# A change to a kernel

A Trainium2 kernel in Tile. Each change is traced through the code before it is run; then its result is given, and at the end why.

## The inputs

From the reference program:

~~~python
kernel_name = 'mk_gnn_preln_d1_gnn_r16_673c24'
~~~

The reference program's inputs, by name, type and shape:

~~~text
x: float32 [1024, 512]
src: int32 [16384]
dst: int32 [16384]
L0_gnn_cond: float32 [16, 256, 512]
L0_gnn_bn_w: float32 [512]
L0_gnn_bn_b: float32 [512]
L0_gnn_gcn_in_w: float32 [512, 512]
L0_gnn_gcn_in_b: float32 [512]
L0_gnn_gcn_out_w: float32 [512, 512]
L0_gnn_gcn_out_b: float32 [512]
L0_gnn_Wq: float32 [4, 512, 512]
L0_gnn_Wk: float32 [4, 512, 512]
L0_gnn_Wv: float32 [4, 512, 512]
L0_gnn_Wo: float32 [4, 512, 512]
L0_gnn_ln2_w: float32 [4, 512]
L0_gnn_ln2_b: float32 [4, 512]
L0_gnn_ln3_w: float32 [4, 512]
L0_gnn_ln3_b: float32 [4, 512]
L0_gnn_geglu_w: float32 [4, 512, 4096]
L0_gnn_geglu_b: float32 [4, 4096]
L0_gnn_ffo_w: float32 [4, 2048, 512]
L0_gnn_ffo_b: float32 [4, 512]
~~~

## The kernel

This version passes the check below. Parts that the changes do not touch are left out, as marked.

~~~python
from contextlib import ExitStack, contextmanager, nullcontext
import concourse.bass as bass
import concourse.tile as tile
from concourse import mybir
from concourse.masks import make_identity
from concourse._compat import with_exitstack
F32 = mybir.dt.float32
F16 = mybir.dt.float16
BF16 = mybir.dt.bfloat16
F32R = mybir.dt.float32r
I32 = mybir.dt.int32
AF = mybir.ActivationFunctionType
OP = mybir.AluOpType
AX = mybir.AxisListType
P = 128
# ... lines 16 to 46 left out
):
# ... lines 48 to 52 left out
    L = Wq.shape[0]
# ... lines 54 to 56 left out
    NB = N // P
    KC = D // P
# ... lines 59 to 65 left out
    const = ctx.enter_context(tc.tile_pool(name="const", bufs=1))
    slots = ctx.enter_context(tc.tile_pool(name="slots", bufs=36))
    work = ctx.enter_context(tc.tile_pool(name="work", bufs=10))
    hpool = ctx.enter_context(tc.tile_pool(name="hpool", bufs=1))
    rows = ctx.enter_context(tc.tile_pool(name="rows", bufs=1))
    small = ctx.enter_context(tc.tile_pool(name="small", bufs=4))
    dram = ctx.enter_context(tc.tile_pool(name="dram", bufs=1, space=bass.MemoryType.DRAM))
    psum = ctx.enter_context(tc.tile_pool(name="psum", bufs=8, space=bass.MemoryType.PSUM))
    @contextmanager
    def waiting_for(ins, engine):
        traced = nc.cur_bb.bb.instructions
        n = len(traced)
        yield
        for i in traced[n:]:
            if i.engine == engine:
                tc.add_manual_dep(i, ins.ins.name, mybir.DependencyInfo(
                    mybir.DependencyClass.Sync, mybir.DependencyReason.DATA))
    @contextmanager
    def in_order(engine):
        traced = nc.cur_bb.bb.instructions
        n = len(traced)
        before = next((i for i in reversed(traced) if i.engine == engine), None)
        yield
        for i in traced[n:]:
            if i.engine == engine:
                if before is not None:
                    tc.add_manual_dep(i, before.name, mybir.DependencyInfo(
                        mybir.DependencyClass.NoSync, mybir.DependencyReason.DATA))
                before = i
    def bank(name):
        return psum.tile([P, 512], F32, tag="bank", name=name)
    def t512(name, dtype=F32):
        return work.tile([P, 512], dtype, tag="t512", name=name)
    def slot(name):
        return slots.tile([P, 2, 512], F32, tag="slot", name=name)
    def slots_of(n, name):
        return [slot(f"{name}_{i}") for i in range(n)]
    def load_w(w2d, name):
        w = slots_of(2, name)
        for i in range(2):
            load_w.last = nc.sync.dma_start(
# ... lines 107 to 112 left out
            t, bass.AP(tensor=vec.tensor, offset=vec.offset + offset, ap=[[0, P], [1, D]])
        )
        return t
    def four(t):
        return t.rearrange("p (a b) -> p a b", a=4)
    def rsqrt(var, name, eps=0.0):
# ... lines 119 to 125 stand in the diff
        nc.vector.tensor_scalar(y.bitcast(I32), v.bitcast(I32), -0.5, RSQRT_SEED, OP.mult, OP.add)
        for i in range(3):
            a = t("a")
            nc.vector.scalar_tensor_tensor(a, y, -0.5, v, OP.mult, OP.mult)
            b = t("b")
            nc.vector.tensor_tensor(b, a, y, OP.mult)
# ... lines 132 to 135 left out
    def moments_into(mv, xts, name):
        for i, xt in enumerate(xts):
            st = small.tile([P, 6], F32, tag="st", name=f"st_{name}_{i}")
            nc.vector.bn_stats(st, xt)
            nc.vector.bn_aggr(mv[:, 2 * i:2 * i + 2], st)
    def deviations(mv, name):
        return rsqrt(mv.rearrange("p (n c) -> p n c", c=2)[:, :, 1], name, EPS)
    def moments(xts, name, kept=None):
        mv = kept
        if mv is None:
            n = len(xts)
            mv = small.tile([P, 2 * n], F32, tag=f"mv{n}", name=f"mv_{name}", bufs=2)
        moments_into(mv, xts, name)
        return mv, deviations(mv, name)
    def scaled(xts, mv, rstd, name, to=None):
        xns = []
        for i, xt in enumerate(xts):
            xn = to[i] if to else t512(f"xn_{name}_{i}")
            scaled.last = nc.vector.tensor_scalar(xn, xt, mv[:, 2 * i:2 * i + 1],
                                                  rstd[:, i:i + 1], OP.subtract, OP.mult)
            xns.append(xn)
        return xns
    def normalised(xts, name):
        return scaled(xts, *moments(xts, name), name)
    def transposed(t, name, each=lambda ins: ins):
        pt = bank(f"tr_{name}")
        for k in range(4):
            transposed.last = each(nc.tensor.transpose(pt[:, k * P:(k + 1) * P],
# ... lines 164 to 196 left out
    def turn_cond(g, by=(0, 1), each=lambda ins: ins):
        t = slots_of(2, f"ct_0_{g}")
        for i, ctile in enumerate(raw_conds.pop(g)):
            pt = four(transposed(ctile, f"cond_{g}_{i}", each))
            for k in range(2):
                to, of = t[k][:, :, i * P:(i + 1) * P], pt[:, 2 * k:2 * k + 2, :]
                if by[k]:
                    nc.vector.tensor_copy(to, of)
                else:
                    nc.scalar.copy(to, of)
        raw_x[0, g] = t
    raw_conds, raw_x = {}, {}
    def fetch_cond(g):
        if g < NG:
            raw_conds[g] = [t512(f"cond_{g}_{i}") for i in range(2 * MB)]
            for i, ctile in enumerate(raw_conds[g]):
# ... lines 213 to 219 left out
    def load_cond(l, g):
        if g < NG:
            raw_x[l, g] = slots_of(2, f"ct_{l}_{g}")
# ... lines 223 to 228 left out
    def multiply(to, left, right, cols_of, start, each=lambda ins: ins):
        for n, (l0, l1, r0, r1) in enumerate(cols_of):
# ... lines 231 to 238 left out
    def left_parts(x, name):
        parts = [slots_of(2, f"{n}_{name}") for n in ("ah", "al", "as")]
# ... lines 241 to 247 left out
    def right_parts(x, name, room=None):
        parts = [slots_of(len(x), f"{n}_{name}") for n in ("bh", "bl", "bs")]
        for i, (h, l, s, x) in enumerate(zip(*parts, x)):
# ... lines 251 to 263 left out
    def split_cond(l, g):
        if g < NG:
            if l == 0:
                save_cond(g)
            conds[g] = left_parts(raw_x.pop((l, g)), f"c_{l}_{g}")
    conds = {}
    def plain(to, left, c, right, of=range(KC)):
# ... lines 271 to 273 left out
    class Twelve:
        def __init__(self, name, left, c, right, to, by):
            self.name, self.left, self.c, self.right = name, left, c, right
            self.to, self.by = to, by
        def multiply(self, which, start, stop):
            left, right = self.left[which], self.right[which]
            for k in range(KC):
                pin(nc.tensor.matmul(self.bank,
                                     twelve_bits(left[k // 2])[:, k % 2,
                                                               self.c * P:(self.c + 1) * P],
                                     twelve_bits(right[k // 2])[:, k % 2, :],
                                     start=start and k == 0, stop=stop and k == KC - 1,
                                     skip_group_check=True))
        def begin(self):
            self.bank = bank(self.name)
            self.multiply(0, True, False)
            self.multiply(1, False, True)
            nc.scalar.mul(self.bank, self.bank, 1.0 + TINY)
# ... lines 292 to 300 stand in the diff
            if i:
                units[i - 1].end()
# ... lines 303 to 315 stand in the diff
    gp = graph.enter_context(tc.tile_pool(name="graph", bufs=1))
    edges_i = gp.tile([ET, 2, P], I32, name="edges_i")
    nc.sync.dma_start(edges_i[:, 0, :], src.rearrange("(t p) -> t p", p=P))
    nc.scalar.dma_start(edges_i[:, 1, :], dst.rearrange("(t p) -> t p", p=P))
    xs = slots_of(NB // 2, "x")
    xb = [xs[nb // 2][:, nb % 2, :] for nb in range(NB)]
    for nb in range(NB):
# ... lines 323 to 331 left out
    ids = gp.tile([P, N], F16, name="ids")
    tid = gp.tile([P, 1], I32, name="tid")
    nc.gpsimd.iota(tid, pattern=[[0, 1]], base=0, channel_multiplier=1)
    n_cols = cols.shape[1]
    prow = gp.tile([n_cols, P], F32, name="prow")
    at = 0
# ... lines 338 to 343 left out
    grow = gp.tile([P, P], F32, name="grow")
# ... lines 345 to 348 left out
    edges_f = gp.tile([ET, 3, P], F32, name="edges_f")
    nc.vector.tensor_copy(edges_f[:, 2, :], edges_i[:, 1, :])
    first = gp.tile([P, 2], F32, name="first")
# ... lines 352 to 354 left out
    part_i = gp.tile([ET, 2, P], I32, name="part_i")
    nc.vector.tensor_scalar(part_i[:, 0, :], edges_i[:, 0, :], P - 1, None, OP.bitwise_and)
    nc.vector.tensor_scalar(part_i[:, 1, :], edges_i[:, 0, :], 7, None, OP.logical_shift_right)
    high = gp.tile([ET, P], F32, name="high")
# ... lines 359 to 363 left out
    ends = gp.tile([P, 2], F32, name="ends")
    nc.vector.tensor_reduce(ends[:, 0:1], edges_f[:, 2, :], AX.X, OP.min)
    nc.vector.tensor_reduce(ends[:, 1:2], edges_f[:, 2, :], AX.X, OP.max)
    outside = gp.tile([P, 2], F32, name="outside")
    nc.vector.tensor_tensor(outside[:, 0:1], ends[:, 0:1], first[:, 0:1], OP.is_lt)
    outside_last = nc.vector.tensor_tensor(outside[:, 1:2], ends[:, 1:2], first[:, 1:2], OP.is_ge)
    pe = bank("edges")
    for i in range(2):
        nc.tensor.transpose(pe[:, i * P:(i + 1) * P], edges_f[:, i, :], ident)
    pout = bank("outside")
    nc.tensor.matmul(pout[:1, :2], ones, outside, start=True, stop=True)
    pc = bank("pc")
    nc.tensor.transpose(pc[:, :n_cols], prow, ident[:n_cols, :n_cols])
    pg = bank("pg")
    nc.tensor.transpose(pg[:, :P], grow, ident)
    edges_t = gp.tile([P, 2, ET], F32, name="edges_t")
    nc.scalar.copy(edges_t, pe[:, :2 * P].rearrange("p (a b) -> p a b", a=2))
    low_t, key_t = edges_t[:, 0, :], edges_t[:, 1, :]
    minus_low = gp.tile([P, ET], F32, name="minus_low")
    nc.scalar.mul(minus_low, pe[:, :P], -1.0)
    n_out = gp.tile([1, 2], F32, name="n_out")
    nc.vector.tensor_copy(n_out, pout[:1, :2])
    total_out = gp.tile([1, 1], I32, name="total_out")
    nc.vector.tensor_tensor(total_out, n_out[:, 0:1], n_out[:, 1:2], OP.add)
    nc.scalar.copy(cols, pc[:, :n_cols])
    nc.scalar.copy(gcols, pg[:, :P])
    ids_made = nc.scalar.copy(ids, ids_f)
    (_, load_act, load_pe, load_dve, _), (unsorted,) = nc.values_load_multi_w_load_instructions(total_out, min_val=0,
                                                                   max_val=2 * P)
    with tc.issue_after(load_pe.ins), tc.issue_after(load_act.ins):
        turn_cond(0, (0, 0))
    cond_turned = transposed.last
    h0T = [slots_of(2, f"h0T{i}") for i in range(2)]
    with tc.issue_after(outside_last.ins):
        mean, root = moments(xb, "x", x_mean.rearrange("p a b -> p (a b)"))
    with tc.issue_after(numbered.ins):
        nc.gpsimd.tensor_copy(x_root, root)
    for nb, xn in enumerate(scaled(xb, mean, root, "x", xb)):
        with tc.issue_after(cond_turned.ins):
            pt = transposed(xn, f"x{nb}")
        c0 = (nb % 4) * P
        for k in range(2):
            with tc.issue_after(ids_made.ins):
# ... lines 407 to 413 stand in the diff
    for k in range(KC):
        nc.vector.bn_aggr(bmv[:, k, :], bst[:, k, :, :].rearrange("p a b -> p (a b)"))
    brs = rsqrt(bmv[:, :, 1], "bn", EPS)
    bscale, bmean, bshift = (small.tile([P, KC], F32, tag=f"{n}", name=f"{n}", bufs=1)
                             for n in ("bscale", "bmean", "bshift"))
    nc.vector.tensor_tensor(bscale, brs, cols[:, BNW:BNW + KC], OP.mult)
    nc.vector.tensor_tensor(bmean, bmv[:, :, 0], bscale, OP.mult)
    nc.vector.tensor_tensor(bshift, cols[:, BNB:BNB + KC], bmean, OP.subtract)
    for i in range(2):
        for k in range(KC):
# ... lines 424 to 427 left out
            else:
                shifted_last = nc.scalar.activation(hk, hk, AF.Identity, bias=bshift[:, k:k + 1],
                                                    scale=bscale[:, k:k + 1])
    def project_steps(nb, hT, w, name, emit):
        ph = bank(f"hw_{name}_{nb}")
# ... lines 433 to 440 left out
        for _ in project_steps(*args):
            pass
    def rows_of(name):
        pairs = slots_of(NB // 2, name)
# ... lines 445 to 447 left out
    C = slots_of(NB, "c")
    counts = [by_sources(c.bitcast(F32R)) for c in C]
    ident_16 = gp.tile([P, P], BF16, name="ident_16")
# ... lines 451 to 453 left out
    pdeg = bank("deg")
    HALF = P // 2
    def degrees(d, of, part):
# ... lines 457 to 460 left out
        degrees.last = nc.tensor.matmul(pdeg[:, d:d + 1], of_d, ones, start=True, stop=True,
                                        skip_group_check=True)
    def low_hot(t, name):
        hot = gp.tile([P, P], BF16, tag="low", name=name, bufs=5)
        nc.vector.tensor_scalar(hot, ids[:, :P], low_t[:, t:t + 1], None, OP.is_equal)
        return hot
    def low_hots(t, n):
        off = gp.tile([P, n, P], BF16, tag="off", name=f"off_{t}", bufs=2)
        for i in range(n):
            nc.scalar.activation(off[:, i, :], ids[:, :P], AF.Abs, bias=minus_low[:, t + i:t + i + 1])
        nc.scalar.activation(off, off, AF.Relu, bias=1.0, scale=-1.0)
# ... lines 472 to 476 left out
    def count(t):
        if t % 8 == 0:
            lows.update(zip(range(t + 4, t + 8), low_hots(t + 4, 4)))
        low = lows.pop(t) if t in lows else low_hot(t, f"lo_{t}")
        hot = gp.tile([P, NB, WIN], BF16, tag="hot", name=f"hot_{t}", bufs=10)
        nc.vector.tensor_scalar(hot.rearrange("p s n -> p (s n)"), ids[:, :NB * WIN],
                                key_t[:, t:t + 1], None, OP.is_equal)
        for j in touched(t):
            begun = j in acc
            if not begun:
                acc[j] = bank(f"cs_{j}")
# ... lines 488 to 494 left out
            nc.tensor.matmul(to[:, :, n0 - j * HALF:n1 - j * HALF],
                             low, hot[:, :, n0 - first_of[t]:n1 - first_of[t]],
                             start=not begun, stop=done, skip_group_check=True)
            if done:
                nc.scalar.copy(counts[j // 2][:, :, j % 2 * HALF:(j % 2 + 1) * HALF], to)
                counted[j] = t
        for j, when in list(counted.items()):
            if t - when >= 8:
                if j % 2:
                    degrees(j // 2, C[j // 2], t512(f"part_{j // 2}"))
                del counted[j]
    def count_any():
        pe = bank("edges_any")
        for i, of in enumerate((edges_f[:, 2, :], high)):
# ... lines 509 to 514 left out
        for quarter in range(4):
            of = [bank(f"ca_{quarter}_{s}") for s in range(4)]
            n0 = quarter * 2 * P
            for t in range(ET):
                low = low_hot(t, f"la_{quarter}_{t}")
                for s in range(NB):
                    hot = gp.tile([P, 2 * P], BF16, tag="hot", name=f"ha_{quarter}_{t}_{s}",
                                  bufs=10)
# ... lines 523 to 534 left out
            for s in range(4):
                for i in range(2):
                    for q in range(2):
                        nc.scalar.copy(by_sources(whole[q])[:, 2 * s + i, :],
                                       of[s][:, (2 * i + q) * P:(2 * i + q + 1) * P])
            for q in range(2):
                d = 2 * quarter + q
                degrees(d, whole[q], hall[:, 7, :])
                nc.scalar.copy(C[d].bitcast(F32R), whole[q])
                nc.vector.tensor_tensor(whole[q], whole[q], C[d], OP.subtract)
                nc.sync.dma_start(left_dram[d].rearrange("p (a b) -> p a b", a=2), whole[q])
        root = rsqrt(pdeg[:, :NB], "deg_any")
        begin_h()
        add_left(sums, hs_in, h, root, "in")
# ... lines 549 to 551 left out
    def add_left(left, rows, to, root, name):
        for d in range(NB):
            nc.sync.dma_start(left.rearrange("p a b -> p (a b)"), left_dram[d])
            pl = bank(f"left_{name}_{d}")
            for s in range(NB):
                of = by_sources(left)[:, s, :]
                nc.vector.tensor_scalar(of, of, root[:, s:s + 1], None, OP.mult)
                nc.tensor.matmul(pl, of, rows[s], start=(s == 0), stop=(s == NB - 1))
            nc.vector.scalar_tensor_tensor(to[d], pl, root[:, d:d + 1], to[d], OP.mult, OP.add)
    begin_h()
    hs_in = rows_of("hs_in")
    steps = (step for nb in range(NB)
             for step in project_steps(nb, h0T, w_in, "in",
                                       lambda nb, ph: nc.scalar.copy(hs_in[nb], ph)))
    turn_cond(1, (0, 0))
    begun = {n: slots_of(2, f"{n}_begun") for n in ("k0", "v0", "k1")}
    def begin(n, c, left, right):
        a = bank(f"begun_{n}_{c}")
        plain(a, left, c, right)
        nc.scalar.copy(begun[n][c // 2][:, c % 2, :], a)
    with tc.issue_after(shifted_last.ins):
        for c in range(2):
            begin("k0", c, raw_wk, raw_x[0, 0])
    with ExitStack() as behind:
# ... lines 576 to 581 left out
        for _ in steps:
            pass
        first_v = bank("begun_v0")
        plain(first_v, raw_x[0, 0], 0, raw_wv, range(2))
        with tc.issue_after(load_dve.ins):
            for j in counted:
                if j % 2:
                    degrees(j // 2, C[j // 2], t512(f"part_{j // 2}"))
        with tc.issue_after(degrees.last.ins):
            plain(first_v, raw_x[0, 0], 0, raw_wv, range(2, KC))
        nc.scalar.copy(begun["v0"][0][:, 0, :], first_v)
    with tc.If(unsorted > 0):
        count_any()
    root = rsqrt(pdeg[:, :NB], "deg")
    with waiting_for(rsqrt.first, mybir.EngineType.PE):
        begin("k1", 0, raw_wk, raw_x[0, 1])
    def of_twelve_bits(rows):
        return [t.bitcast(F32R) for t in rows]
    def aggregate(parts, name, emit):
        for ds in [(0, 1), *((d,) for d in range(2, NB))]:
            pa = [bank(f"agg_{name}_{d}") for d in ds]
            for s in range(NB):
                for d, to in zip(ds, pa):
                    for i, part in enumerate(parts):
# ... lines 606 to 610 left out
    def aggregate_turned(pa, counts, parts, sources, half, stop):
        for k in range(KC):
            for s in sources:
                for i, part in enumerate(parts):
# ... lines 615 to 631 left out
    parts_pool = graph.enter_context(tc.tile_pool(name="parts", bufs=NB))
    high_rows = [parts_pool.tile([P, 512], F32, tag="high", name=f"high_{nb}") for nb in range(NB)]
    parts_in = of_twelve_bits(high_rows), of_twelve_bits(rows_of("hs_low"))
    for nb in range(NB):
        own, hi = hs_in[nb], high_rows[nb]
        if nb == NB - 1:
            nc.scalar.mul(own, own, root[:, nb:nb + 1])
            nc.scalar.copy(parts_in[0][nb], own)
            last_low = nc.gpsimd.tensor_tensor(parts_in[1][nb], own, hi, OP.subtract)
        else:
            nc.scalar.mul(parts_in[0][nb], own, root[:, nb:nb + 1])
            nc.vector.scalar_tensor_tensor(parts_in[1][nb], own, root[:, nb:nb + 1], hi,
                                           OP.mult, OP.subtract)
    nc.gpsimd.tensor_copy(dinv, root)
    def into_h(d, pa):
        nc.vector.scalar_tensor_tensor(h[d], pa, root[:, d:d + 1], h[d], OP.mult, OP.add)
    def acc_tile(name):
        return accs.tile([P, 512], F32, tag="acc", name=name)
    def turn(xn, to_halves, c0, wcol, bcol, name, by=(0, 1), each=lambda ins: ins):
        pt = transposed(xn, name, each)
        for k in range(KC):
# ... lines 653 to 655 left out
            if by[k % 2]:
                nc.vector.tensor_scalar(to, of, w, b, OP.mult, OP.add)
            else:
                nc.scalar.activation(to, of, AF.Identity, bias=b, scale=w)
    def weight_sums(w, name):
        s = slots_of(2, name)
        blk = blocks_of_w(w)
        s1, s2, s4 = (halves_of(s[i // 2][:, i % 2, :]) for i in range(3))
        weight_sums.last = sums_of_a(nc.gpsimd, *blk, s1, s2, s4)
        return [blk[0], blk[1], s4, blk[3], s1, s2, blk[2]]
    def scores(l, g, qT, kT):
        c0 = (g % 4) * P
        probs = {}
        banks = [bank(f"sc_{l}_{g}_{u}") for u in range(4)]
# ... lines 670 to 678 left out
        for u in range(4):
# ... lines 680 to 685 left out
            for a in range(2):
                nc.scalar.activation(pr3[:, a, :], ps3[:, a, :], AF.Exp,
                                     bias=nmax[:, a:a + 1], accum_out=tot[:, a:a + 1])
# ... lines 689 to 740 left out
        for to, of, less in ((t1, b12, b11), (t3, b22, b12), (t2, b22, t1), (t4, b21, t2)):
# ... lines 742 to 752 left out
        pair_sums.last = t.tensor_tensor(s4, a12, s2, OP.subtract)
        return [a11, a12, s4, a22, s1, s2, a21], more[:, M:], acc_tile(f"ou_{n}")
    def attn_out_pair(g, left, p1, kept, right, ab, cd, each=lambda ins: ins):
# ... lines 756 to 799 left out
    class Quad:
# ... lines 801 to 804 left out
        def product(self, i, to, start, each=lambda ins: ins):
# ... lines 806 to 817 left out
        def rest(self, fill):
            n, bias = self.n, gcols[:, self.cv:self.cv + 1]
# ... lines 820 to 823 left out
            def add(to, x, y):
                self.last = pin(nc.vector.tensor_tensor(to, x, y, OP.add))
# ... lines 826 to 841 left out
            pin(nc.vector.scalar_tensor_tensor(f0, self.a, bias, g0, OP.add, OP.mult))
            pin(nc.vector.scalar_tensor_tensor(f1, d, bias, g1, OP.add, OP.mult))
            fill()
    SPLIT = (0, 5, 6, 4, 1, 3)
    def begin_right(name, x, h, s):
        nc.scalar.mul(h.bitcast(F32R), x, INWARD / TINY)
        for k in range(2):
            more = t512(f"{name}_{k}")
# ... lines 850 to 862 left out
        for at in range(0, x.shape[-1], 512):
# ... lines 864 to 869 left out
    class Chunk:
        def __init__(self, l, r, c):
            self.n, self.c = f"{l}_{r}_{c}", c
            self.cv = l * 2 * DFF // P + r * KC + c
            self.x = [flat(slot(f"gxa_{self.n}")), t512(f"gxb_{self.n}")]
            if c % 2 == 0:
                tag = ("row", "last")[c // 2]
                Chunk.room = rows.tile([P, D], F32, tag=tag, name=f"gy_{self.n}")
            self.last = columns_of(Chunk.room)[:, c % 2]
            for k, n in enumerate((2, 1)):
# ... lines 880 to 885 left out
        def sums(self):
            a, b = (columns_of(x) for x in self.x)
            for to, x, y, op in ((a[:, 3], a[:, 2], b[:, 1], OP.add),
                                 (a[:, 2], a[:, 0], a[:, 2], OP.subtract),
                                 (a[:, 1], a[:, 3], a[:, 0], OP.subtract),
                                 (self.last, b[:, 0], a[:, 1], OP.subtract)):
                pin(nc.gpsimd.tensor_tensor(to, x, y, op))
        def split(self, low):
            if low:
                to = [t512(f"g{n}b_{self.n}") for n in "hls"]
# ... lines 896 to 908 left out
        def begin(self, i):
            to = self.banks[i] = bank(f"g{i}_{self.n}")
# ... lines 911 to 913 left out
        def scale(self, i):
            to = self.begin(i)
            pin(nc.scalar.mul(to, to, 1.0 + TINY))
# ... lines 917 to 923 left out
        def gate(self, to, of):
            cg = self.cv + DFF // P
            pin(nc.scalar.activation(to, of, AF.Gelu, bias=gcols[:, cg:cg + 1]))
        def steps(self, sum_next):
            n, bias = self.n, gcols[:, self.cv:self.cv + 1]
# ... lines 929 to 931 left out
            self.scale(0)
            self.scale(5)
            yield
            s1, u2, u3 = (acc_tile(f"g{x}_{n}") for x in ("s1", "u2", "u3"))
            pin(nc.scalar.copy(s1, self.end(0)))
            self.scale(6)
# ... lines 938 to 941 left out
            self.scale(4)
# ... lines 943 to 954 left out
            for k in range(2):
                pin(nc.tensor.matmul(d, self.last[:, k, :], self.rights[2][:, k, :], start=False,
                                     stop=k == 1, skip_group_check=True))
            f0, f1 = self.f.of(self.c)
            pin(nc.vector.scalar_tensor_tensor(f0, a, bias, g0, OP.add, OP.mult))
            add(d, d, u2)
            yield
            pin(nc.vector.scalar_tensor_tensor(f1, d, bias, g1, OP.add, OP.mult))
    class Gated:
        def __init__(self, l, r):
            self.n, self.tiles, self.s = f"{l}_{r}", [], None
        def of(self, c):
            if c == len(self.tiles):
                self.tiles.append(slot(f"fT_{self.n}_{c}"))
            return [self.tiles[c][:, i, :] for i in range(2)]
        def sums(self, c, t=nc.vector, each=lambda ins: ins):
# ... lines 971 to 974 left out
            if c == 2:
                self.s = slots_of(3, f"fs_{self.n}")
# ... lines 977 to 980 left out
            Gated.last = each(t.tensor_tensor(s4, a12, s2, OP.subtract))
        def left(self):
            blocks = [[self.of(2 * j + k)[i] for k in range(2)] for i in range(2) for j in range(2)]
            return order7(blocks, *([x[:, k, :] for k in range(2)] for x in self.s))
# ... lines 985 to 987 left out
    def ffn_out(l, r, s, left, right, kept, each=lambda ins: ins, beside=()):
        n = f"{l}_{r}_{s}"
        u = kept[s]
        a, b, c, d = (bank(f"{x}_{n}") for x in ("fa", "fb", "fc", "fd"))
# ... lines 992 to 1003 left out
        if r:
            each(nc.vector.tensor_tensor(u, a, u, OP.add))
            for do in beside[2:]:
                do()
        else:
            nc.scalar.copy(u, a)
# ... lines 1010 to 1018 left out
        for do in beside[:1]:
# ... lines 1020 to 1022 left out
        for do in beside[1:2]:
# ... lines 1024 to 1030 left out
    class QueryQuad:
# ... lines 1032 to 1037 left out
        def first(self):
            self.a = bank(f"qa_{self.n}")
            self.product(0, self.a, True)
            self.s1 = acc_tile(f"qs1_{self.n}")
            nc.scalar.copy(self.s1, self.a)
        def second(self):
            self.product(1, self.a, False)
            nc.scalar.copy(self.to[0][0], self.a)
        def rest(self):
            def add(to, of, term):
                nc.vector.tensor_tensor(to, of, term, OP.add)
            b, c, d = (bank(f"{x}_{self.n}") for x in ("qb", "qc", "qd"))
# ... lines 1050 to 1060 left out
    def queries(l, wq):
        qT = [slots_of(2, f"qT_{l}_{i}") for i in range(2)]
        right = [lnT[0][0], lnT[0][1], lnT[1][1], lnS[2], lnS[0], lnS[1], lnT[1][0]]
        quads = [QueryQuad(l, c, wq, right, qT) for c in range(2)]
# ... lines 1065 to 1071 left out
    def ln_sums(l):
        wide = four_wide(f"ln2S_{l}")
        return [wide[:, :2, :], wide[:, 2:, :], slot(f"ln2S_{l}")]
    def sum_first(t, nb):
        c0 = nb % 4 * P
        of = [lnT[i][k][:, :, c0:c0 + P] for k in range(2) for i in range(2)]
        return sums_of_b(t, *of, *(x[:, :, c0:c0 + P] for x in lnS))
    xns = {}
    mv_first = [small.tile([P, 2 * 4], F32, tag="mv_first", name=f"mv_first_{i}", bufs=2)
                for i in range(2)]
    def into_h_and_norm(d, pa):
        into_h(d, pa)
        moments_into(mv_first[d // 4][:, d % 4 * 2:d % 4 * 2 + 2], [h[d]], f"ln2_0_{d}")
        if d == 3:
            scale_first(0, deviations(mv_first[0], "ln2_0_0"))
    def scale_first(half, root):
        blocks = range(4 * half, 4 * half + 4)
        xns.update(zip(blocks, scaled([h[nb] for nb in blocks], mv_first[half], root,
                                      f"ln2_0_{4 * half}")))
# ... lines 1091 to 1104 stand in the diff
                                              bufs=2)
# ... lines 1106 to 1112 stand in the diff
            turn(xn, lnT[nb // 4], c0, LN2W + l * KC, LN2B + l * KC, f"ln2_{l}_{nb}", each=pin)
    nc.vector.tensor_scalar(cols[:, :2 * L * KC], cols[:, :2 * L * KC], DH ** -0.5, None, OP.mult)
    lnT = [slots_of(2, f"ln2T_0_{i}") for i in range(2)]
    wk = right_parts(raw_wk, "wk_0")
    split_cond(0, 0)
    wv = right_parts(raw_wv, "wv_0")
    aggregate(parts_in, "in", into_h_and_norm)
    graph.close()
    accs = ctx.enter_context(tc.tile_pool(name="accs", bufs=6))
    wos = ctx.enter_context(tc.tile_pool(name="wos", bufs=1))
    def four_wide(name):
        return wos.tile([P, 4, 512], F32, tag="wos", name=name)
    def load_last():
        w = load_w(gcn_out_w, "w_out")
        pairs = slots_of(NB // 2, "base")
        for i, pair in enumerate(pairs):
            nc.sync.dma_start(pair, base_dram[2 * i:2 * i + 2].rearrange("n p d -> p n d"))
        again = [t.bitcast(F32R).rearrange("p a b -> p (a b)") for t in slots_of(NB, "ce")]
        for to, of in zip(again, c_dram):
            nc.gpsimd.dma_start(to, of.rearrange("p d n -> p (d n)"))
        nc.sync.dma_start(dinv_dram.rearrange("n p -> p n"), dinv)
        row = [t512(f"dinv_{half}") for half in range(2)]
        for half in range(2):
            of = dinv_dram[4 * half:4 * half + 4].rearrange("n p -> (n p)")
            nc.sync.dma_start(row[half], bass.AP(tensor=of.tensor, offset=of.offset,
                                                 ap=[[0, P], [1, 512]]))
        return w, [pairs[nb // 2][:, nb % 2, :] for nb in range(NB)], again, row
    wq = load_w(Wq[0], "wq_0")
    ffb = load_row(ffo_b, 0, "ffb_0")
    with tc.issue_after(load_w.last.ins):
# ... lines 1143 to 1149 stand in the diff
        else:
# ... lines 1151 to 1164 stand in the diff
            fetch_cond(2)
        sum_first(nc.vector, 2)
        sum_first(nc.vector, 3)
        split_cond(l, 1)
        qT = queries(l, wq)
        wo = load_w(Wo[l], f"wo_{l}")
# ... lines 1171 to 1175 left out
        def take_ln3():
            ln3T.extend(slots_of(2, f"ln3T_{l}_{i}") for i in range(2))
            ln3S.extend(slots_of(3, f"ln3S_{l}"))
            right.extend([ln3T[0][0], ln3T[0][1], ln3T[1][1], ln3S[2], ln3S[0], ln3S[1],
                          ln3T[1][0]])
        def ln3_norm(*blocks, behind=None):
            with tc.issue_after(behind.ins) if behind else nullcontext():
                if blocks:
                    of = [h[nb] for nb in blocks]
                    name = f"ln3_{l}_{blocks[0]}"
                    xns.update(zip(blocks, scaled(of, *moments(of, name), name)))
        def ln3_turn(nb, by=(0, 1), each=lambda ins: ins):
            turn(xns.pop(nb), ln3T[nb // 4], nb % 4 * P, LN3W + l * KC, LN3B + l * KC,
                 f"ln3_{l}_{nb}", by, each)
# ... lines 1190 to 1204 left out
        def base_of(nb):
            (xt, bias_out), xn = fetched.pop(nb), acc_tile(f"again_{nb}")
            nc.scalar.activation(xn, xt, AF.Relu, bias=x_shift[:, nb:nb + 1],
                                 scale=x_root[:, nb:nb + 1])
            nc.vector.tensor_tensor(xt, xt, bias_out, OP.add)
            nc.vector.tensor_tensor(xt, xt, xn, OP.add)
            nc.sync.dma_start(base_dram[nb], xt)
# ... lines 1212 to 1218 stand in the diff
        for g in range(NG - 1):
            if g == NG - 2:
                take_ln3()
                raw = load_geglu(l, 0)
            probs = scores(l, g, qT, kTs.pop(g))
            for end in ends:
                end()
            if g == NG - 2:
                with waiting_for(scores.last, mybir.EngineType.Pool):
                    left = geglu_weights(l, 0, *raw)
            if not g:
                with waiting_for(scores.last, mybir.EngineType.Pool):
# ... lines 1231 to 1237 stand in the diff
                    k[i - 2].end()
            k[-2].end()
            v = values(l, g + 1, wv)
            oTs.append(mix(l, g, probs, vs.pop(g), (k[-1].end, nothing, v[0].begin)))
            if g == NG - 2:
                ln3_norm(g - 2, g - 1)
# ... lines 1244 to 1247 left out
            if g % 2:
                blocks = pair_sums(l, g - 1, oTs)
                oTs.clear()
            with tc.issue_after(pair_sums.last.ins) if g % 2 else nullcontext():
# ... lines 1252 to 1258 left out
            if g % 2:
                pair = attn_out_pair(g - 1, *blocks, wo7, bank(f"oab_{l}_{g}"), bank(f"ocd_{l}_{g}"),
                                     pin)
                next(pair)
                if g > 1:
                    moments_into(mv_kept[:, 2 * (g - 3):2 * (g - 1)], [h[g - 3], h[g - 2]],
                                 f"ln3_{l}_{g - 3}")
# ... lines 1266 to 1288 left out
        probs = scores(l, g, qT, kTs.pop(g))
# ... lines 1290 to 1294 left out
        oT = mix(l, g, probs, vs.pop(g), (nothing, quads[2].first, nothing), lambda ins: ins)
        ln3_norm(g - 1)
        attn_out(l, g, oT, wo)
        xns[g], = normalised([h[g]], f"ln3_{l}_{g}")
# ... lines 1299 to 1310 left out
        last = l == L - 1
        lnT = None
        kept = [t512(f"kept_{l}_{i}") for i in range(2)]
# ... lines 1314 to 1316 left out
        more.extend(wide[:, 2 * i:2 * i + 2, :] for i in range(2))
        begun = {i: (right[i], *more[2 * n:2 * n + 2]) for n, i in enumerate(SPLIT)}
        Chunk.rights = {2: right[2]}
        def finish_rights(*of):
            for i in of:
                x, high, mid = begun[i]
# ... lines 1323 to 1327 left out
        def all_parts():
            for i in (0, 1, 5, 6, 4, 3):
                yield from begin_right(f"gt_{l}_{i}", *begun[i])
# ... lines 1331 to 1336 left out
        for c, q in enumerate(quads):
            q.rest(fill)
            if c == 0:
                with waiting_for(q.last, mybir.EngineType.Pool):
                    wff = out_weights(nc.gpsimd, l, 0, raw_out)
            f.sums(c, nc.gpsimd if c < 3 else nc.vector, pin)
        for _ in parts:
# ... lines 1344 to 1346 left out
        def load():
            if chunks:
                ready.append(Chunk(l, *chunks.pop(0)))
# ... lines 1350 to 1364 left out
        ffn_out(l, 0, 0, f.left(), wff, kept, pin, (lambda: finish(6), split_both))
        load()
        sum_chunk(1)
        ffn_out(l, 0, 1, f.left(), wff, kept, pin,
# ... lines 1369 to 1374 left out
        before = None
        for r in range(1, R):
            for c in range(KC):
                chunk = ready.pop(0)
# ... lines 1379 to 1397 left out
                if output:
                    ffn_out(l, r - 1, c, kept_f.left(), wff, kept, pin,
# ... lines 1400 to 1404 left out
        for _ in range(3):
# ... lines 1406 to 1408 left out
        if last:
            w_out, base, again, dinv_row = load_last()
            with waiting_for(Gated.last, mybir.EngineType.Pool):
                w_out = out_weights(nc.gpsimd, L, 0, w_out)
            ffn_out(l, R - 1, 0, fT, wff, kept)
        else:
# ... lines 1415 to 1417 left out
            wk = [[], [], []]
            def split_wk(i):
                for part, t in zip(wk, right_parts(raw_wk[i:i + 1], f"wk_{l + 1}_{i}")):
                    part.extend(t)
# ... lines 1422 to 1424 left out
            half = [0, 1, 4, 5], [2, 3, 6, 7]
            with in_order(mybir.EngineType.DVE):
                ffn_out(l, R - 1, 0, fT, wff, kept, pin, (lambda: split_wk(0), lambda: split_wk(1)))
                ffn_out(l, R - 1, 1, fT, wff, kept, pin, (lambda: ready_first(l + 1, half[0]),
                                                          lambda: None, condition_and_moments))
                wq = load_w(Wq[l + 1], f"wq_{l + 1}")
# ... lines 1431 to 1441 stand in the diff
        nc.scalar.mul(parts_out[0][nb], h[nb], dinv[:, nb:nb + 1])
        nc.vector.scalar_tensor_tensor(parts_out[1][nb], h[nb], dinv[:, nb:nb + 1],
                                       hs_out[0][nb], OP.mult, OP.subtract)
    for nb in (0, 1, 4, 5):
        into_parts(nb)
    ffn_out(L - 1, R - 1, 1, fT, wff, kept)
    for nb in (6, 7, 2, 3):
        into_parts(nb)
    pas = []
    for half in range(2):
        pas.append([bank(f"agg_out_{half}_{k}") for k in range(KC)])
        for _ in aggregate_turned(pas[half], again, parts_out, (0, 1, 4, 5), half, False):
            pass
    aT = [slots_of(2, f"aT_{half}") for half in range(2)]
# ... lines 1456 to 1458 left out
    s1, s2, s3, s4 = slots_of(4, "as")
    def scale(half, k):
        nc.vector.tensor_tensor(aT[half][k // 2][:, k % 2, :], pas[half][k], dinv_row[half], OP.mult)
    def sum_up(to, x, y, op, i):
        nc.vector.tensor_tensor(to[:, i, :], x[:, i, :], y[:, i, :], op)
    for k in aggregate_turned(pas[0], again, parts_out, (6, 7, 2, 3), 0, True):
        scale(0, k)
    for k in aggregate_turned(pas[1], again, parts_out, (6, 7, 2, 3), 1, True):
        scale(1, k)
# ... lines 1468 to 1471 left out
    class Rows:
        def __init__(self, p):
            self.p, self.at = p, slice(p * P, (p + 1) * P)
            self.x = bank(f"px_{p}")
# ... lines 1476 to 1480 left out
        def add(self, row, at, of, engine=nc.vector):
# ... lines 1482 to 1486 left out
        def first(self):
            self.product(0, self.x[:, :M], True)
            nc.scalar.copy(self.w[:, :M], self.x[:, :M])
        def second(self):
            self.product(1, self.x[:, :M], False)
        def shared(self):
            self.y = bank(f"py_{self.p}")
# ... lines 1494 to 1528 left out
def kernel(**inputs):
# ... lines 1530 to 1536 left out
    for name in _INS:
        a = _np.ascontiguousarray(inputs[name])
        arrays[f"in_{name}_dram"] = a
        args.append(
# ... lines 1541 to 1545 left out
    args.append(
# ... lines 1547 to 1552 left out
~~~

## The check

Each version is built for the chip and then run in the instruction-level simulator with its race detector on. The run must end, and the outputs must be finite and agree with the reference within bounds. A version can fail by a data race, a semaphore race, a deadlock, NaN or inf, wrong values, a read of memory that it has not written, or a refusal by the build. The simulator fills memory that was never written with NaN and refuses most reads of bytes that still belong to an earlier tile. Tile gives a tile its slot at its first write; tiles of one tag take their slots in the order in which the code first writes them, while other ready work may be reordered; a deadlock over slots is found when the kernel is built. The race detector takes semaphore waits and drains, with what follows from them, as order. Queue order serves between TensorE's matmuls and transposes, except in the row-tile case below; on another engine it does not order a compute instruction's write after an earlier compute instruction's read, whatever the distance. It also counts as data races, when nothing orders them, two engines on one PSUM bank and 32-partition quadrant, reads included; two matmuls from different row tiles of one tiling mode into one bank and quadrant; and two Pool instructions in which different Q7 cores both read or both write the same 16 partitions, the cores being counted from each operand's start partition. A wait on an engine's compute instruction covers its earlier compute instructions. Most reads of SBUF or PSUM bytes last written under another tensor's name are refused, padding included.

## Change 1, to the kernel above

~~~diff
--- before.py
+++ after.py
@@ -119,7 +119,7 @@
         k = var.shape[1]
         def t(n, dtype=F32):
             return small.tile([P, k], dtype, tag=f"rs_{n}{k}", name=f"{n}_{name}",
-                              bufs=4 if k == 1 else 2)
+                              bufs=4 if k == 1 or n == "y" else 2)
         v = t("v")
         rsqrt.first = nc.vector.tensor_scalar(v, var, float(eps), None, OP.add)
         y = t("y")
@@ -292,9 +292,9 @@
         def end(self):
             self.multiply(2, False, True)
             if self.by:
-                nc.vector.tensor_copy(self.to, self.bank)
+                nc.vector.tensor_copy(self.to(), self.bank)
             else:
-                nc.scalar.copy(self.to, self.bank)
+                nc.scalar.copy(self.to(), self.bank)
     def staggered(units, beside):
         for i, u in enumerate(units):
             u.begin()
@@ -303,13 +303,20 @@
             if i in beside:
                 beside[i]()
         units[-1].end()
-    def keys(l, g, wk, begun=None, n=0, by=(0, 1)):
-        kTs[g] = begun or slots_of(2, f"kT_{l}_{g}")
-        return [Twelve(f"k_{l}_{g}_{c}", wk, c, conds[g], kTs[g][c // 2][:, c % 2, :], by[c % 2])
-                for c in range(n, KC)]
-    def values(l, g, wv, begun=None, n=0, by=(0, 1)):
-        vs[g] = begun or slots_of(2, f"v_{l}_{g}")
-        return [Twelve(f"v_{l}_{g}_{c}", conds[g], c, wv, vs[g][c // 2][:, c % 2, :], by[c % 2])
+    def blocks_in(kept, g, name):
+        def block(c):
+            def to():
+                if g not in kept:
+                    kept[g] = slots_of(2, name)
+                return kept[g][c // 2][:, c % 2, :]
+            return to
+        return block
+    def keys(l, g, wk, n=0, by=(0, 1)):
+        to = blocks_in(kTs, g, f"kT_{l}_{g}")
+        return [Twelve(f"k_{l}_{g}_{c}", wk, c, conds[g], to(c), by[c % 2]) for c in range(n, KC)]
+    def values(l, g, wv, n=0, by=(0, 1)):
+        to = blocks_in(vs, g, f"v_{l}_{g}")
+        return [Twelve(f"v_{l}_{g}_{c}", conds[g], c, wv, to(c), by[c % 2])
                 for c in range(n, 2 * MB)]
     kTs, vs = {}, {}
     graph = ExitStack()
@@ -407,7 +414,7 @@
                 nc.scalar.activation(h0T[nb // 4][k][:, :, c0:c0 + P],
                                      four(pt)[:, 2 * k:2 * k + 2, :], AF.Relu)
     bmv = small.tile([P, KC, 2], F32, tag="bmv", name="bmv", bufs=1)
-    bst = small.tile([P, KC, 2, 6], F32, tag="bst", name="bst", bufs=1)
+    bst = gp.tile([P, KC, 2, 6], F32, name="bst")
     for i in range(2):
         for k in range(KC):
             nc.vector.bn_stats(bst[:, k, i, :], h0T[i][k // 2][:, k % 2, :])
@@ -1091,14 +1098,16 @@
         scale_first.last = scaled.last
     def scaled_by_act(blocks, mv, root, name):
         n = len(blocks)
-        less = small.tile([P, 4], F32, tag="less", name=f"less_{name}", bufs=1)[:, :n]
+        less = small.tile([P, 4], F32, tag="less", name=f"less_{name}", bufs=2)[:, :n]
         scaled_by_act.last = nc.vector.scalar_tensor_tensor(less, mv.rearrange("p (n c) -> p n c", c=2)[:, :, 0], -1.0,
                                        root, OP.mult, OP.mult)
-        for i, nb in enumerate(blocks):
-            xns[nb] = t512(f"xn_{name}_{nb}")
-            nc.scalar.activation(xns[nb], h[nb], AF.Identity, bias=less[:, i:i + 1],
-                                 scale=root[:, i:i + 1])
-    mv_ready = {}
+        def scale():
+            for i, nb in enumerate(blocks):
+                xns[nb] = t512(f"xn_{name}_{nb}")
+                nc.scalar.activation(xns[nb], h[nb], AF.Identity, bias=less[:, i:i + 1],
+                                     scale=root[:, i:i + 1])
+        return scale
+    mv_ready, to_scale = {}, []
     def take_moments(l, blocks):
         n = len(blocks)
         mv = mv_ready[blocks[0]] = small.tile([P, 2 * n], F32, tag=f"mv{n}", name=f"mv_{l}_{blocks[0]}",
@@ -1106,7 +1115,7 @@
         moments_into(mv, [h[nb] for nb in blocks], f"ln2_{l}_{blocks[0]}")
     def ready_first(l, blocks):
         mv, name = mv_ready.pop(blocks[0]), f"ln2_{l}_{blocks[0]}"
-        scaled_by_act(blocks, mv, deviations(mv, name), name)
+        to_scale.append(scaled_by_act(blocks, mv, deviations(mv, name), name))
     def turn_first(l, blocks):
         for nb in blocks:
             xn, c0 = xns.pop(nb), nb % 4 * P
@@ -1143,7 +1152,7 @@
         for d in range(NB):
             nc.sync.dma_start(c_dram[:, :, d, :].rearrange("s p n -> p s n"), by_sources(C[d]))
     for l in range(L):
-        lnS = ln_sums(l)
+        lnS = []
         if l:
             units = keys(l, 0, wk, by=(0, 0)) + values(l, 0, wv, by=(0, 0))
             to_turn = [0, 1, 4, 5], [2, 3, 6, 7]
@@ -1151,14 +1160,27 @@
             scale_first(1, deviations(mv_first[1], "ln2_0_4"))
             with waiting_for(scale_first.last, mybir.EngineType.Pool):
                 wq = weight_sums(wq, "wqs_0")
-            units = keys(0, 0, wk, begun["k0"], 2) + values(0, 0, wv, begun["v0"], 1)
+            kTs[0], vs[0], kTs[1] = (begun[n] for n in ("k0", "v0", "k1"))
+            units = keys(0, 0, wk, 2) + values(0, 0, wv, 1)
             to_turn = [0, 1, 2, 3], [4, 5, 6, 7]
         def turn_some():
+            nonlocal lnT, wq
+            if l:
+                lnT = [slots_of(2, f"ln2T_{l}_{i}") for i in range(2)]
             turn_first(l, to_turn[0])
+            lnS.extend(ln_sums(l))
             if l:
                 sum_first(nc.gpsimd, 0)
                 sum_first(nc.gpsimd, 1)
-        staggered(units, {4 if l else 2: turn_some, len(units) - 1: lambda: turn_first(l, to_turn[1])})
+                with waiting_for(scaled_by_act.last, mybir.EngineType.Pool):
+                    wq = weight_sums(wq, f"wqs_{l}")
+        beside = {len(units) - 1: lambda: turn_first(l, to_turn[1])}
+        if l:
+            beside.update({1: to_scale.pop(0), 4: turn_some, 5: to_scale.pop(0)})
+            with in_order(mybir.EngineType.Activation):
+                staggered(units, beside)
+        else:
+            staggered(units, {2: turn_some, **beside})
         if not l:
             sum_first(nc.gpsimd, 0)
             sum_first(nc.gpsimd, 1)
@@ -1212,7 +1234,7 @@
         mv_kept = mv_first[0]
         def scale_kept():
             root = deviations(mv_kept, f"ln3_{l}_0")
-            scaled_by_act(range(4), mv_kept, root, f"ln3_{l}")
+            scaled_by_act(range(4), mv_kept, root, f"ln3_{l}")()
         def nothing():
             pass
         oTs, ends = [], []
@@ -1231,7 +1253,7 @@
                     wo7 = wo_sums(wo)
             if g in (1, 2):
                 fetch_x(2 * l + g - 1)
-            k = keys(l, g + 1, wk, *((begun["k1"], 1) if l == 0 and g == 0 else ()))
+            k = keys(l, g + 1, wk, 1 if l == 0 and g == 0 else 0)
             for i, u in enumerate(k):
                 u.begin()
                 if i > 1:
@@ -1431,11 +1453,8 @@
                 ffb = load_row(ffo_b, (l + 1) * D, f"ffb_{l + 1}")
                 load_cond(l + 1, 1)
                 wv = right_parts(raw_wv, f"wv_{l + 1}")
-                lnT = [slots_of(2, f"ln2T_{l + 1}_{i}") for i in range(2)]
                 take_moments(l + 1, half[1])
                 ready_first(l + 1, half[1])
-            with waiting_for(scaled_by_act.last, mybir.EngineType.Pool):
-                wq = weight_sums(wq, f"wqs_{l + 1}")
     hs_out = [rows_of("hs_high_out"), rows_of("hs_low_out")]
     parts_out = [of_twelve_bits(rows) for rows in hs_out]
     def into_parts(nb):
~~~

### Trace

1. The hunks in order.
 - `rsqrt`: tag `rs_y{k}` goes from 2 to 4 buffers for k other than 1.
 - `Twelve.end`: `self.to` becomes a call.
 - `keys`/`values`: the destination slots come from a closure, `blocks_in`, and the `begun` argument goes.
 - `bst` moves from `small` to `gp`.
 - `scaled_by_act`: `less` gets 2 buffers, and the ACT work is returned as `scale`, collected in `to_scale`.
 - Layer start: `lnS` is filled late; `lnT`, the `wq` sums and both scales move into `staggered`, under `in_order(Activation)` for l > 0.
 - `scale_kept` calls the closure at once; the call of `keys` in the group loop changes its arguments.
 - The old `lnT` and `weight_sums` lines at the end of a layer go.

2. Destination closures. `keys` sets `to = blocks_in(kTs, g, ...)`, which is `block`; `to(c)` returns the inner function, with c bound per call. `end` calls `self.to()`, which yields `kept[g][c // 2][:, c % 2, :]`, the same view as before. Does a stale `kTs[0]` survive from layer 0 into layer 1? `kTs.pop(g)` and `vs.pop(g)` remove each entry when it is used, so layer 1 makes new slots at its first `end`. Tile grants a slot at the first write, which was already in `end`, so the slot order is unmoved here.

3. Layer 0: `kTs[0], vs[0], kTs[1] = (begun[n] for n in ("k0", "v0", "k1"))` runs before the units. `keys(0, 0, wk, 2)` ends c = 2, 3; `values(0, 0, wv, 1)` ends c = 1 to 3; `keys(0, 1, wk, 1)` finds `kTs[1]` present. The columns written ahead (by `begin` k0: c 0 and 1, k1: c 0; by its own copy v0: c 0) stay in the same tiles. The later rebinding of `begun` inside the layer comes after these uses. Every column has a writer under its own tile.

4. Group loop: can `vs.pop(g)` run before `vs[g]` exists? For g = 0 the entry is made before `staggered` in layer 0, and during `staggered` for l > 0. For g + 1, `k[-2].end()` and earlier ends create `kTs[g+1]` before its `scores`. The ends of `v` run either in the lines left out or through `for end in ends`, which stands before `mix` with `vs.pop(g)`. The last group's ends lie in lines left out; they had to write the values before `mix` already. An end that precedes `mix` also creates the entry.

5. `nonlocal lnT, wq`. Both are assigned directly in the enclosing kernel function (`lnT = [slots_of(...)]`, `wq = load_w(...)`), so the declaration is legal. Between `lnT = None` in one layer and `turn_some` in the next, is `lnT` read? `turn_first` is reached only from `turn_some`, after the assignment, and from the last unit, later still. `sum_first` and `queries` follow.

6. `lnS = []` then `lnS.extend(ln_sums(l))`: three entries, as `ln_sums` returns three. For l > 0 the extension stands before `sum_first(nc.gpsimd, 0)`; for l = 0 `turn_some` at unit 2 precedes the `sum_first` calls after `staggered`. `lnS[2]` in `queries` is therefore present.

7. Trip of `staggered` for l = 1. With 512 columns per condition slot filled by `2 * MB` blocks of 128, there are 4 value units and 4 key units, 8 in all.
 - i = 1: begin 1, end 0, scale `[0, 1, 4, 5]`.
 - i = 4: begin 4, end 3, `turn_some` pops xns 0, 1, 4, 5.
 - i = 5: scale `[2, 3, 6, 7]`.
 - i = 7: turn these.
 `to_scale.pop(0)` is evaluated in dict order, so the first half is at key 1. `ready_first` appended half[0], then half[1]. The list is empty again after the update. For l = 0, `{2: turn_some, **beside}` has 5 units and keys 2 and 4, as before; a dict display accepts integer keys.

8. Does the late scale read the right `h`? The closure keeps `blocks`, `less` and `root` per call. Half [0, 1, 4, 5] is final before its moments; the second `ffn_out` (s = 1) accompanies the other half. The printed layer start writes no `h` before the units. Later attention writes to `h` follow in code and Tile orders them after the ACT reads.

9. Lifetimes in `small`. Both roots and both `less` tiles now live together until units 1 and 5. `less` has 2. While the second `rsqrt` runs, root 0 is held and a Newton step needs an old and at most a new `y`: 3 of 4. The update of `y` is left out, so suppose four `y` tiles per call in rotation: the second root would want the first root's buffer, and DVE would wait for the scale at unit 1. That scale needs units 0 and 1, which need `wk`, `conds[0]` and banks, all produced earlier than `ready_first(l + 1, half[1])`. No cycle under either policy. `scale_kept` takes a third `less` after both are released.

10. `t512`: formerly eight xns were live before any turn, out of 10. Now four are written at unit 1, turned at unit 4, four more at unit 5. The demand falls.

11. Slots, 36. At `turn_some` in l = 1: wk 6, wv 6, conds[0] 6, raw_x[1, 1] 2, kT 2, v up to 2, lnT 4, `lnS` 1, wq 2, its sums 2: 33. The sums merely get slots later than before. Running the code in printed order therefore finds room at every first write.

12. `in_order(Activation)`: each ACT instruction gets a NoSync edge to the preceding ACT instruction in trace order. Edges point backwards only. Could ACT order plus 8 banks lock? Each unit opens one bank at `begin` and frees it one unit later, and a turn's bank is read at once, so printed order needs only a few banks. ACT to PE and ACT to DVE data remain under Tile's own semaphores; nothing was taken out of tracking.

13. `waiting_for(scaled_by_act.last, Pool)` inside `turn_some`: the last call was `ready_first(l + 1, half[1])` of the previous layer, whose `less` write on DVE is traced earlier. `weight_sums` reads the raw `wq` loaded by `load_w(Wq[l + 1], ...)` and is finished in code before `queries(l, wq)`. The Pool operands are SBUF slots, not PSUM, which GpSimd cannot access.

14. `bst` in `gp`: all its reads (`bn_aggr`) precede `graph.close()`; same shape, same slices. A later pool on the same bytes writes before reading.

15. Space. Printed pools: slots 36 × 4096 = 147456; work 20480; accs 6 × 2048 = 12288; wos 8192. `h` as 8 tiles of 2048 would add 16384, `row` and `last` 4096: 208896 of about 212992 bytes usable by the Trainium skill's SBUF page. The rest holds `const` and `small`, whose sizes lie partly in lines left out. The change takes 192 bytes (`bst`) from `small` and adds two `y` buffers for each k of 2, 4 and 8 and one `less`: about 7 × 32 = 224 if padded to 32 bytes. Net about +32 bytes after the graph phase. In the graph phase itself `bst` still counts, so +224 there. The full total cannot be formed; a refusal for space stays possible.

16. Weighing. No stale name, missing writer or slot cycle was found. The riskiest new access is the late ACT read of `root` and `less` for the first half, which stay held until then; `bufs=2` on `less` and 4 on `y` give the later tiles room beside them. The residual risk is SBUF space. The forecast is that the version passes.

Verdict before the run: it passes the check (chance of passing: 79 in 100).

### Result

The version passed the check. It also gave the right result on a Trainium2 chip.

## Why change 1 passed

A near version deadlocked:

~~~text
DeadlockException: Deadlock detected!
Tile y_ln2_1_2_19924 (needed by I-19925, InstTensorScalarPtr from kernel.py::133) is waiting for a slot of tag 'rs_y4' of pool 'small' (bufs=2); all of that tag's slots are held by y_ln2_1_0_19854, y_ln2_1_2_19918.
If the tiles on a line above must be live at the same time, raise bufs= for their tag or give some of them another tag.
  line 1557, in kernel: with _tile.TileContext(nc) as tc:
~~~

From that version to this one (the hunks that bear on the fault; 5 others are left out):

~~~diff
--- before.py
+++ after.py
@@ -120,5 +120,5 @@
         def t(n, dtype=F32):
             return small.tile([P, k], dtype, tag=f"rs_{n}{k}", name=f"{n}_{name}",
-                              bufs=4 if k == 1 else 2)
+                              bufs=4 if k == 1 or n == "y" else 2)
         v = t("v")
         rsqrt.first = nc.vector.tensor_scalar(v, var, float(eps), None, OP.add)
@@ -1154,11 +1161,18 @@
             with waiting_for(scale_first.last, mybir.EngineType.Pool):
                 wq = weight_sums(wq, "wqs_0")
-            units = keys(0, 0, wk, begun["k0"], 2) + values(0, 0, wv, begun["v0"], 1)
+            kTs[0], vs[0], kTs[1] = (begun[n] for n in ("k0", "v0", "k1"))
+            units = keys(0, 0, wk, 2) + values(0, 0, wv, 1)
             to_turn = [0, 1, 2, 3], [4, 5, 6, 7]
         def turn_some():
+            nonlocal lnT, wq
+            if l:
+                lnT = [slots_of(2, f"ln2T_{l}_{i}") for i in range(2)]
             turn_first(l, to_turn[0])
+            lnS.extend(ln_sums(l))
             if l:
                 sum_first(nc.gpsimd, 0)
                 sum_first(nc.gpsimd, 1)
+                with waiting_for(scaled_by_act.last, mybir.EngineType.Pool):
+                    wq = weight_sums(wq, f"wqs_{l}")
         beside = {len(units) - 1: lambda: turn_first(l, to_turn[1])}
         if l:
@@ -1440,9 +1454,6 @@
                 load_cond(l + 1, 1)
                 wv = right_parts(raw_wv, f"wv_{l + 1}")
-                lnT = [slots_of(2, f"ln2T_{l + 1}_{i}") for i in range(2)]
                 take_moments(l + 1, half[1])
                 ready_first(l + 1, half[1])
-            with waiting_for(scaled_by_act.last, mybir.EngineType.Pool):
-                wq = weight_sums(wq, f"wqs_{l + 1}")
     hs_out = [rows_of("hs_high_out"), rows_of("hs_low_out")]
     parts_out = [of_twelve_bits(rows) for rows in hs_out]
~~~

The fragile spot is the first half's root, a `rs_y4` tile. Its ACT reads are now deferred to unit 1 of `staggered`, behind unit 0's `end` copy under `in_order(mybir.EngineType.Activation)`. Meanwhile the second half's `rsqrt` must run on DVE.

The near version kept `bufs=2`. Its message shows `y_ln2_1_0_19854` (that root) and `y_ln2_1_2_19918` holding both slots while `y_ln2_1_2_19924` waits. The message does not name the return path. Likely it is this: the near version wrote the `wq` sums before the units, waiting for `scaled_by_act.last`, which needs the second root. Tiles of tag "slot" are first written in code order, so unit 0's `kT` slot waits behind those sums. The scale that frees the first root waits behind unit 0's copy.

Here `bufs=4 if k == 1 or n == "y" else 2` gives the second Newton chain its tiles beside the held root. `weight_sums` moves into `turn_some` at unit 4, after the scale at unit 1. Either edit likely cuts that cycle; each alone was not run.

In the kernel before the change two buffers sufficed because `scaled_by_act` issued its ACT reads at once, outside any ACT chain. The slot rule comes from the check's text and the message.

The trace in hindsight. The forecast was right. Step 9 decided it: the held root plus an old and a new `y` make 3 of 4, and the message shows the same three against two slots. One statement there is incomplete: "which need `wk`, `conds[0]` and banks". Unit 0's `end`, ahead of the scale in the ACT chain, also needs a `kT` slot. So the tie to `weight_sums`, which step 11 treats as "merely get slots later", was missed, although that move likely cuts the same cycle. The 33 slots, 208896 bytes and 192 bytes recount correctly. Step 9 assumed the left-out `y` update, and step 15 lacked the sizes of `const` and `small`; the build passing settles the space doubt and the slot doubt.

To carry over. When the reads of a small rotating tile are deferred into an ordered engine chain, count its buffers with the held tile included, and check whether any instruction ahead in that chain waits for a slot behind work that needs the same tag.
